# A change to a kernel

A Trainium2 kernel in raw Bass. Each change is traced through the code before it is run; then its result is given, and at the end why.

## The inputs

From the reference program:

~~~python
kernel_name = 'mk_conv_preact_d2_conv_nchw128_c6f1c3'
~~~

The reference program's inputs, by name, type and shape:

~~~text
x: float32 [104, 128, 16, 16]
L0_conv_w_in: float32 [384, 128]
L0_conv_b_in: float32 [384]
L0_conv_w_out: float32 [128, 128]
L0_conv_b_out: float32 [128]
L1_conv_w_down: float32 [128, 128, 9]
L1_conv_w_up: float32 [128, 128, 9]
L1_conv_w_right: float32 [128, 128, 9]
L1_conv_w_left: float32 [128, 128, 9]
~~~

## The kernel

This version passes the check below.

~~~python
from contextlib import ExitStack
import numpy as np
import concourse.bass as bass
from concourse import mybir
F32 = mybir.dt.float32
F32R = mybir.dt.float32r
ACT = mybir.ActivationFunctionType
ALU = mybir.AluOpType
AX = mybir.AxisListType
IMAGES, C, SIDE = 104, 128, 16
L = SIDE * SIDE
T = 26
B = IMAGES // T
HEADS = 4
DH = C // HEADS
SCALE = float(DH) ** -0.5
GROUP = C // 32
TAPS = 9
STEPS = SIDE - 1
QT = L // 128
UNITS = HEADS * QT
PARTS = 3 * DH
ROWS = PARTS + 2
W_Q, W_K, W_V, W_O, AVG, IDENT, BIAS = 0, 128, 256, 384, 512, 640, 768
B_Q, B_K, B_V, B_O = BIAS, BIAS + 1, BIAS + 2, BIAS + 3
SMALL = BIAS + 4
def neighbours():
    angles = [(0, 90), (0, -90)]
    for i in range(1, 4):
        angles += [(45 * j, -90 + 45 * i) for j in range(8)]
    angles = np.array(angles)
    d = np.abs(angles.reshape(T, 1, 2) - angles.reshape(1, T, 2))
    d = np.sum(np.minimum(d, 360 - d), axis=2)
    near = d == 45
    near[0, -8::2] = True
    near[-8::2, 0] = True
    near[1, 2:10:2] = True
    near[2:10:2, 1] = True
    return [[int(j) for j in np.argwhere(near[i]).reshape(-1)] for i in range(T)]
NEAR = neighbours()
def column(j, rings=(1, 2, 3)):
    return [2 + 8 * (i - 1) + j for i in rings]
ORDER = (column(1) + column(2, (2, 1, 3)) + column(0) + column(3) + column(7) + [0, 1]
         + column(4) + column(6, (1, 3, 2)) + column(5))
PREP = (column(1) + column(2, (2,)) + column(0, (2,)) + column(2, (1, 3)) + column(0, (1, 3)) + column(3)
        + [0, 1] + column(7) + column(4) + column(6) + column(5))
LEAD = 14
KEYS = [NEAR[m] for m in ORDER]
UNIT0 = [2 * sum(len(n) for n in KEYS[:p]) for p in range(T + 1)]
ALL_UNITS = UNIT0[T]
PAIRS = ALL_UNITS // 2
NEEDS = [max(PREP.index(m) for m in KEYS[p]) for p in range(T)]
LAST_USE = [max(p for p in range(T) if m in KEYS[p]) for m in range(T)]
assert sorted(ORDER) == sorted(PREP) == list(range(T))
for _j, _m in enumerate(PREP):
    assert LAST_USE[_m] < T + _j - LEAD
    assert _j - LEAD + 2 <= min(_p for _p in range(T) if _m in KEYS[_p]) - 2
PLACE = (list(range(4)) * T)[:20] + [0, 1, 2, 0, 1, 2]
PLACE_USES = [PLACE.count(k) for k in range(4)]
P_RING, S_RING = 4, 2
TILE = 4
def place_before(p):
    return max(q for q in range(-T, p) if PLACE[q % T] == PLACE[p])
def live(b, t):
    return not isinstance(b, int) or 0 <= b * T + t < IMAGES
def prepared(b, i):
    b, j = (b + 1, i - (T - LEAD)) if i >= T - LEAD else (b, i + LEAD)
    return (b, j) if not isinstance(b, int) or 0 <= b < B else None
def need(engine, semaphore, b, per_sample, count):
    if not isinstance(b, int):
        engine.wait_ge(semaphore, b * per_sample + count)
    elif b * per_sample + count > 0:
        engine.wait_ge(semaphore, b * per_sample + count)
def walk(engine, body):
    body(-1, range(8 * (T - LEAD - 1), 8 * T))
    body(0, range(8 * T))
    with engine.Fori(1, B - 1) as b:
        body(b, range(8 * T))
    body(B - 1, range(8 * T))
    body(B, range(20))
def build(nc, x, small, w_sweep, out):
    y_dram = nc.dram_tensor("y_after_attention", (IMAGES, C, L), F32, kind="Internal").ap()
    parts_dram = nc.dram_tensor("parts_of_k_and_q", (T, 4, C, L), F32, kind="Internal").ap()
    x_b = x.rearrange("(b t) c l -> b t c l", t=T)
    y_b = y_dram.rearrange("(b t) c l -> b t c l", t=T)
    x_all = x.rearrange("i c l -> c i l")
    y_all = y_dram.rearrange("i c l -> c i l")
    out_all = out.rearrange("i c l -> c i l")
    ctx = ExitStack()
    attention = ExitStack()
    with ctx:
        def sem(name):
            return ctx.enter_context(nc.semaphore(name))
        def sb(stack, name, shape, dt=F32):
            return stack.enter_context(nc.sbuf_tensor(name, shape, dt))
        cst = sb(ctx, "cst", [128, SMALL])
        stats = sb(ctx, "stats", [128, IMAGES, 6])
        work = sb(ctx, "work", [128, 5, IMAGES])
        norm = sb(ctx, "norm", [128, 2, IMAGES])
        out_bias = sb(ctx, "out_bias", [128, 1])
        ones = sb(ctx, "ones", [128, DH])
        kstack = sb(attention, "kstack", [128, T, HEADS, L], F32R)
        v = sb(attention, "v", [128, T, QT * C])
        probs = sb(attention, "probs", [128, P_RING, HEADS * L])
        sums = sb(attention, "sums", [128, S_RING, HEADS * L])
        qstack = sb(attention, "qstack", [128, 4, HEADS, L], F32R)
        x_k = sb(attention, "x_k", [128, 2, L])
        g = sb(attention, "g", [128, 2, L])
        kq = sb(attention, "kq", [128, 2, 2, L])
        parts = sb(attention, "parts", [128, 2, 4, L], F32R)
        x_t = sb(attention, "x_t", [128, 2, L])
        row_max = sb(attention, "row_max", [128, 2, UNITS, 2])
        neg_max = sb(attention, "neg_max", [128, UNITS])
        max_parts = sb(attention, "max_parts", [128, 2, 2 * UNITS], F32R)
        max_rows = sb(attention, "max_rows", [2 * UNITS, 2, 128], F32R)
        recip = sb(attention, "recip", [128, L])
        attn = sb(attention, "attn", [128, 2, L])
        y_t = sb(attention, "y_t", [128, 2, L])
        norm_b = sb(attention, "norm_b", [128, 2, T])
        attention.close()
        PI = 2 * T
        xs = [sb(ctx, f"xs{p}", [128, PI, SIDE, SIDE]) for p in range(2)]
        w_raw = sb(ctx, "w_raw", [128, 2, TAPS * C])
        w_hi = sb(ctx, "w_hi", [128, 4, TAPS * C], F32R)
        w_lo = sb(ctx, "w_lo", [128, 4, TAPS * C], F32R)
        row_hi = sb(ctx, "row_hi", [128, 2, SIDE * T], F32R)
        row_lo = sb(ctx, "row_lo", [128, 2, SIDE * T], F32R)
        y_back = sb(ctx, "y_back", [128, 2, 4 * L])
        ps_t = [ctx.enter_context(nc.psum_tensor(f"ps_t{i}", [128, 512], F32)) for i in range(3)]
        ps_m = [ctx.enter_context(nc.psum_tensor(f"ps_m{i}", [128, 512], F32)) for i in range(2)]
        ps_o = [ctx.enter_context(nc.psum_tensor(f"ps_o{i}", [128, 512], F32)) for i in range(2)]
        ps_x = ctx.enter_context(nc.psum_tensor("ps_x", [128, 512], F32))
        s_small = sem("small_loaded")
        s_const = sem("constants_set")
        s_pre = [sem(f"statistics_x_loaded{i}") for i in range(P_RING)]
        s_read = sem("statistics_x_read")
        s_link = sem("dve_step")
        s_mean = sem("channel_means_made")
        s_var = sem("channel_variances_made")
        s_veps = sem("group_variance_plus_eps_made")
        s_ob = sem("value_bias_projected")
        s_ob2 = sem("output_bias_made")
        s_avg = sem("group_average_made")
        s_rt = sem("square_root_made")
        s_norm = sem("norm_tables_made")
        s_normb = sem("norm_of_sample_ready")
        s_xk = [sem(f"x_to_prepare_loaded{i}") for i in range(2)]
        s_g = sem("g_made")
        s_kq = sem("k_and_q_projected")
        s_kqc = sem("k_and_q_copied")
        s_hi_p = sem("hi_parts_made")
        s_lo_p = sem("lo_parts_made")
        s_vp = sem("v_projected")
        s_v = sem("v_copied")
        s_wr = [sem(f"parts_written{i}") for i in range(2)]
        s_ks = [sem(f"keys_stacked{i}") for i in range(2)]
        s_xt = [sem(f"x_to_add_loaded{i}") for i in range(2)]
        s_qs = [sem(f"query_stacked{i}") for i in range(4)]
        s_ms = [sem(f"row_scores_made{i}") for i in range(2)]
        s_mr = [sem(f"row_max_made{i}") for i in range(2)]
        s_neg = sem("negative_max_made")
        s_mhi = sem("max_hi_made")
        s_mp = sem("max_parts_made")
        s_mt = sem("max_transposed")
        s_mc = sem("max_rows_copied")
        s_mk = [sem(f"max_stacked{i}") for i in range(2)]
        s_t = sem("scores_made")
        s_e = sem("exp_made")
        s_pv = sem("values_product_made")
        s_ps = sem("pair_summed")
        s_d = sem("row_sums_made")
        s_rc = sem("row_sums_inverted")
        s_n = sem("attention_divided")
        s_op = sem("output_projected")
        s_y = sem("y_made")
        s_st = sem("y_stats_made")
        s_ys = [sem(f"y_stored{i}") for i in range(2)]
        s_w = [sem(f"sweep_w_loaded{i}") for i in range(2)]
        s_whi = sem("sweep_w_hi_made")
        s_wsp = sem("sweep_w_split")
        s_yl = [sem(f"first_pair_y_loaded{i}") for i in range(2 * T // 4)]
        s_yl2 = sem("second_pair_y_loaded")
        s_xn = [sem(f"pair_normalised{i}") for i in range(2)]
        s_cv = [sem(f"conv_made{i}") for i in range(2)]
        s_new = [sem(f"new_row_made{i}") for i in range(2)]
        s_hi = [sem(f"row_hi_made{i}") for i in range(2)]
        s_lo = [sem(f"row_lo_made{i}") for i in range(2)]
        s_yb = [sem(f"y_reloaded{i}") for i in range(2)]
        s_yp = sem("pair_b_y_reloaded")
        s_fa = sem("first_pair_added")
        s_fb = sem("second_pair_added")
        s_out = sem("out_stored")
        HALF = T // 2
        FIRST_TILES = -(-T // TILE)
        TILES = IMAGES // TILE
        PG = PI // 4
        FINAL_SPLITS = 62
        FILL = 8 * (T - LEAD)
        def fill_tiles(b, s):
            if not isinstance(b, int) or b != -1 or s < FILL:
                return range(0)
            at = FIRST_TILES + 2 * (s - FILL) // 8
            return range(at, at + 1) if (s - FILL) % 4 == 0 and at < TILES else range(0)
        def filled(b, s):
            return isinstance(b, int) and b == -1 and s == 8 * T - 1
        block = ctx.enter_context(nc.Block())
        FIRST, REST, ALL = slice(0, T), slice(T, IMAGES), slice(0, IMAGES)
        def scores_until(p):
            return UNIT0[p % T + 1] + p // T * ALL_UNITS
        def store(queue, pair, k, added):
            queue.wait_ge(added, k + 1)
            queue.dma_start(out_all[:, pair * PI + 4 * k:pair * PI + 4 * k + 4, :],
                            xs[pair][:, 4 * k:4 * k + 4, :, :].rearrange("c i h w -> c i (h w)")
                            ).then_inc(s_out, 16)
        def parts_of(row, c):
            return row[:, c, :].rearrange("c (p i) -> c p i", i=T)
        def place(d, j):
            return j if d % 2 == 0 else j * -1 + STEPS
        def line(xp, c, d, at):
            one = xp[:, c * T:c * T + T, bass.ds(at, 1), :] if d < 2 else xp[:, c * T:c * T + T, :, bass.ds(at, 1)]
            return one.rearrange("c i a w -> c (a w) i") if d < 2 else one.rearrange("c i h a -> c (h a) i")
        @block.sync
        def _(sp):
            sp.dma_start(cst[:, :], small).then_inc(s_small, 16)
            def load_tile(n):
                if n >= P_RING:
                    sp.wait_ge(s_read, n - P_RING + 1)
                sp.dma_start(probs[:, n % P_RING, :].rearrange("c (i l) -> c i l", l=L),
                             x_all[:, TILE * n:TILE * n + TILE, :]).then_inc(s_pre[n % P_RING], 16)
            for n in range(FIRST_TILES):
                load_tile(n)
            def body(b, slots):
                for s in slots:
                    i, r = divmod(s, 8)
                    for n in fill_tiles(b, s):
                        load_tile(n)
                    if r == 0:
                        nxt = prepared(b, i + 1) if i + 1 < T else prepared(b + 1, 0)
                        if nxt:
                            bp, j = nxt
                            sp.dma_start(x_k[:, j % 2, :], x_b[bp][PREP[j], :, :]).then_inc(s_xk[j % 2], 16)
                        if live(b, i - 1):
                            db, p = divmod(i - 1, T)
                            if not prepared(b, i - 1):
                                need(sp, s_y, b + db, T, p - 1)
                            sp.dma_start(x_t[:, p % 2, :], x_b[b + db][ORDER[p], :, :]).then_inc(s_xt[p % 2], 16)
                    if r == 6 and prepared(b, i):
                        bp, j = prepared(b, i)
                        need(sp, s_lo_p, bp, T, j + 1)
                        sp.dma_start(parts_dram[PREP[j]].rearrange("k c l -> c k l"),
                                     parts[:, j % 2, :, :].bitcast(F32)).then_inc(s_wr[j % 2], 16)
                    before = prepared(b, i - 1)
                    if r == 7 and before:
                        bp, j = before
                        m = PREP[j]
                        need(sp, s_wr[j % 2], bp, 16 * HALF, 16 * (j // 2 + 1))
                        if not prepared(b, i):
                            need(sp, s_ks[j % 2], bp, 48 * HALF, 48 * (j // 2))
                        for row, part in enumerate((0, 1, 0)):
                            sp.dma_start(kstack[DH * row:DH * row + DH, m, :, :].bitcast(F32),
                                         parts_dram[m, part].rearrange("(h d) l -> d h l", d=DH)
                                         ).then_inc(s_ks[j % 2], 16)
                    if r == 5 and live(b, i + 3):
                        db, p = divmod(i + 3, T)
                        need(sp, s_t, b + db, 2 * ALL_UNITS, 2 * scores_until(place_before(p)))
                        for row, part in enumerate((2, 2, 3)):
                            sp.dma_start(qstack[DH * row:DH * row + DH, PLACE[p], :, :].bitcast(F32),
                                         parts_dram[ORDER[p], part].rearrange("(h d) l -> d h l", d=DH)
                                         ).then_inc(s_qs[PLACE[p]], 16)
            walk(sp, body)
            sp.wait_ge(s_st, IMAGES)
            for i in range(2):
                sp.wait_ge(s_ys[i], 16 * B * HALF)
            for d in range(2):
                sp.dma_start(w_raw[:, d, :], w_sweep[:, d, :]).then_inc(s_w[d], 16)
            for k in range(PG):
                sp.dma_start(xs[0][:, 4 * k:4 * k + 4, :, :].rearrange("c i h w -> c i (h w)"),
                             y_all[:, 4 * k:4 * k + 4, :]).then_inc(s_yl[k], 16)
            for d in range(2, 4):
                sp.wait_ge(s_wsp, d - 1)
                sp.dma_start(w_raw[:, d - 2, :], w_sweep[:, d, :]).then_inc(s_w[d - 2], 16)
            for k in range(PG):
                sp.dma_start(xs[1][:, 4 * k:4 * k + 4, :, :].rearrange("c i h w -> c i (h w)"),
                             y_all[:, PI + 4 * k:PI + 4 * k + 4, :]).then_inc(s_yl2, 16)
            for k in range(PG):
                if k >= 2:
                    sp.wait_ge(s_fa, k - 1)
                sp.dma_start(y_back[:, k % 2, :].rearrange("c (i l) -> c i l", l=L),
                             y_all[:, 4 * k:4 * k + 4, :]).then_inc(s_yb[k % 2], 16)
                if k >= 1:
                    store(sp, 0, k - 1, s_fa)
            store(sp, 0, PG - 1, s_fa)
            sp.wait_ge(s_out, 16 * PG)
            sp.dma_start(xs[0][:, :, :, :].rearrange("c i h w -> c i (h w)"),
                         y_all[:, PI:2 * PI, :]).then_inc(s_yp, 16)
            for k in range(PG):
                store(sp, 1, k, s_fb)
            sp.wait_ge(s_out, 16 * 2 * PG)
        @block.gpsimd
        def _(pool):
            pool.memset(ones[:, :], 1.0).then_inc(s_const, 1)
            pool.wait_ge(s_const, 1)
            pool.memset(kstack[PARTS:ROWS, :, :, :].bitcast(F32), 1.0).then_inc(s_const, 1)
            def body(b, slots):
                for s in slots:
                    i, r = divmod(s, 8)
                    if r == 5 and prepared(b, i):
                        bp, j = prepared(b, i)
                        need(pool, s_hi_p, bp, T, j + 1)
                        both = parts[:, j % 2, :, :].rearrange("c (a k) l -> c a k l", k=2)
                        nc.gpsimd.tensor_tensor(both[:, :, 1, :], kq[:, j % 2, :, :], both[:, :, 0, :].bitcast(F32),
                                                ALU.subtract).then_inc(s_lo_p, 1)
                    q, u = divmod(s - 2, 8)
                    if u % 2 == 0 and live(b, q) and u // 2 < len(KEYS[q % T]):
                        db, p = divmod(q, T)
                        n = UNIT0[p] // 2 + u // 2
                        need(pool, s_e, b + db, 2 * ALL_UNITS, 4 * n + 4)
                        need(pool, s_d, b + db, PAIRS, n - S_RING + 1)
                        nc.gpsimd.tensor_tensor(sums[:, n % S_RING, :], probs[:, 2 * n % P_RING, :],
                                                probs[:, (2 * n + 1) % P_RING, :], ALU.add).then_inc(s_ps, 1)
            walk(pool, body)
            pool.wait_ge(s_norm, 3)
            pool.wait_ge(s_yl2, 16 * PG)
            for i in range(PI):
                last = nc.gpsimd.tensor_scalar(xs[1][:, i, :, :], xs[1][:, i, :, :],
                                               norm[:, 0, PI + i:PI + i + 1], norm[:, 1, PI + i:PI + i + 1],
                                               ALU.mult, ALU.add)
            last.then_inc(s_xn[1], 1)
            for c in range(2):
                pool.wait_ge(s_lo[c], FINAL_SPLITS)
            for k in range(PG):
                pool.wait_ge(s_yb[k % 2], 16 * (k // 2 + 1))
                part = xs[0][:, 4 * k:4 * k + 4, :, :].rearrange("c i h w -> c (i h w)")
                nc.gpsimd.tensor_tensor(part, part, y_back[:, k % 2, :], ALU.add).then_inc(s_fa, 1)
        @block.scalar
        def _(act):
            def square_root(which, images):
                act.wait_ge(s_veps, which + 1)
                nc.scalar.activation(work[:, 3, images], work[:, 2, images], ACT.Sqrt).then_inc(s_rt, 1)
            square_root(0, FIRST)
            def body(b, slots):
                for s in slots:
                    i, r = divmod(s, 8)
                    if r == 4 and live(b, i + 1):
                        db, p = divmod(i + 1, T)
                        need(act, s_mc, b + db, T, p + 1)
                        for part in range(2):
                            act.dma_start(
                                qstack[PARTS + part:PARTS + part + 1, PLACE[p], :, :].bitcast(F32)
                                .rearrange("p h (k l) -> p (h k) l", l=128),
                                max_rows[UNITS * part:UNITS * part + UNITS, p % 2, :].bitcast(F32)
                            ).then_inc(s_mk[p % 2], 16)
                    if r == 4 and prepared(b, i):
                        bp, j = prepared(b, i)
                        need(act, s_kq, bp, T, j + 1)
                        need(act, s_lo_p, bp, T, j - 1)
                        for k, bias in enumerate((B_K, B_Q)):
                            nc.scalar.activation(kq[:, j % 2, k, :], ps_x[:, L * k:L * k + L], ACT.Identity,
                                                 bias=cst[:, bias:bias + 1]).then_inc(s_kqc, 1)
                        need(act, s_wr[j % 2], bp, 16 * HALF, 16 * (j // 2))
                        need(act, s_kqc, bp, 2 * T, 2 * j + 2)
                        both = parts[:, j % 2, :, :].rearrange("c (a k) l -> c a k l", k=2)
                        nc.scalar.activation(both[:, :, 0, :], kq[:, j % 2, :, :], ACT.Copy).then_inc(s_hi_p, 1)
                    if live(b, i) and i < T and r < 2 * len(KEYS[i]):
                        n = UNIT0[i] + r
                        for half in range(2):
                            need(act, s_t, b, 2 * ALL_UNITS, 2 * n + half + 1)
                            if half == 0:
                                need(act, s_pv, b, ALL_UNITS, n - P_RING + 1)
                                need(act, s_ps, b, PAIRS, (n - P_RING) // 2 + 1)
                            nc.scalar.activation(probs[:, n % P_RING, 512 * half:512 * half + 512],
                                                 ps_t[(2 * n + half) % 3][:, :], ACT.Exp,
                                                 scale=SCALE).then_inc(s_e, 1)
                    if r == 5 and prepared(b, i):
                        bp, j = prepared(b, i)
                        need(act, s_vp, bp, T, j + 1)
                        need(act, s_pv, bp - 1, ALL_UNITS, UNIT0[LAST_USE[PREP[j]] + 1])
                        nc.scalar.activation(v[:, PREP[j], :], ps_x[:, 0:QT * C], ACT.Copy).then_inc(s_v, 1)
                    if r == 2 and live(b, i - 2):
                        db, p = divmod(i - 2, T)
                        need(act, s_y, b + db, T, p + 1)
                        act.dma_start(y_b[b + db][ORDER[p], :, :], y_t[:, p % 2, :]).then_inc(s_ys[p % 2], 16)
                    if filled(b, s):
                        square_root(1, REST)
            walk(act, body)
            square_root(2, ALL)
            for pair in range(2):
                done, splits = 4 * STEPS * pair, FINAL_SPLITS * pair
                for d in range(4):
                    if d % 2 == 0:
                        if d == 0:
                            act.wait_ge(s_xn[pair], 1)
                        for c in range(2):
                            if splits:
                                act.wait_ge(s_lo[c], splits)
                            nc.scalar.activation(parts_of(row_hi, c), line(xs[pair], c, d, 0),
                                                 ACT.Copy).then_inc(s_hi[c], 1)
                        splits += 1
                    with act.Fori(1, STEPS + 1) as j:
                        for c in range(2):
                            act.wait_ge(s_new[c], j + done)
                            nc.scalar.activation(parts_of(row_hi, c), line(xs[pair], c, d, place(d, j)),
                                                 ACT.Copy).then_inc(s_hi[c], 1)
                    done += STEPS
                    splits += STEPS
        @block.vector
        def _(dve):
            vec = nc.vector
            links = [0]
            def link(ins):
                links[0] += 1
                ins.then_inc(s_link, 1)
                dve.wait_ge(s_link, links[0])
            def norm_tables(which, images):
                mean, var, t2, root, scratch = (work[:, i, images] for i in range(5))
                stat = [stats[:, images, k] for k in range(6)]
                scale, bias = norm[:, 0, images], norm[:, 1, images]
                link(vec.tensor_tensor(t2, stat[1], stat[4], ALU.subtract))
                link(vec.tensor_scalar(scratch, t2, 0.5, None, ALU.mult))
                link(vec.tensor_tensor(t2, scratch, scratch, ALU.mult))
                link(vec.tensor_tensor(var, stat[2], stat[5], ALU.add))
                link(vec.scalar_tensor_tensor(var, var, 1.0 / L, t2, ALU.mult, ALU.add))
                link(vec.tensor_tensor(scratch, stat[1], stat[4], ALU.add))
                vec.tensor_scalar(mean, scratch, 0.5, None, ALU.mult).then_inc(s_mean, 1)
                dve.wait_ge(s_avg, 2 * which + 1)
                link(vec.tensor_tensor(t2, mean, ps_x[:, images], ALU.subtract))
                link(vec.tensor_tensor(scratch, t2, t2, ALU.mult))
                link(vec.tensor_scalar(bias, ps_x[:, images], -1.0, None, ALU.mult))
                vec.tensor_tensor(var, scratch, var, ALU.add).then_inc(s_var, 1)
                dve.wait_ge(s_avg, 2 * which + 2)
                vec.tensor_scalar(t2, ps_x[:, slice(images.start + 128, images.stop + 128)], 1e-5, None,
                                  ALU.add).then_inc(s_veps, 1)
                dve.wait_ge(s_rt, which + 1)
                link(vec.reciprocal(scale, root))
                link(vec.tensor_tensor(scratch, scale, scale, ALU.mult))
                link(vec.tensor_tensor(scratch, scratch, t2, ALU.mult))
                link(vec.tensor_scalar(scratch, scratch, -0.5, 1.5, ALU.mult, ALU.add))
                link(vec.tensor_tensor(scale, scale, scratch, ALU.mult))
                vec.tensor_tensor(bias, bias, scale, ALU.mult).then_inc(s_norm, 1)
                dve.wait_ge(s_norm, which + 1)
            def read_tile(n):
                dve.wait_ge(s_pre[n % P_RING], 16 * (n // P_RING + 1))
                for k in range(TILE):
                    last = vec.bn_stats(stats[:, TILE * n + k, :], probs[:, n % P_RING, L * k:L * k + L])
                last.then_inc(s_read, 1)
            for n in range(FIRST_TILES):
                read_tile(n)
            dve.wait_ge(s_read, FIRST_TILES)
            dve.wait_ge(s_small, 16)
            dve.wait_ge(s_ob, 1)
            vec.tensor_scalar(out_bias[:, :], ps_x[:, 256:257], cst[:, B_O:B_O + 1], None, ALU.add).then_inc(s_ob2, 1)
            norm_tables(0, FIRST)
            def body(b, slots):
                def row_maxima(p, db, w):
                    for half in range(2):
                        n = len(KEYS[p][2 * half:2 * half + 2])
                        need(dve, s_ms[half], b + db, T * UNITS, UNITS * p + w + 1)
                        vec.tensor_reduce(row_max[:, p % 2, w, half:half + 1], ps_m[half][:, 0:n * L],
                                          AX.X, ALU.max).then_inc(s_mr[half], 1)
                def invert(p, db, piece):
                    part = slice(L // 4 * piece, L // 4 * piece + L // 4)
                    if piece == 0:
                        need(dve, s_d, b + db, PAIRS, UNIT0[p + 1] // 2)
                        need(dve, s_n, b + db, T, p)
                    vec.reciprocal(recip[:, part], ps_o[p % 2][:, L + part.start:L + part.stop]).then_inc(s_rc, 1)
                for s in slots:
                    i, r = divmod(s, 8)
                    prep = prepared(b, i)
                    for n in fill_tiles(b, s - 12):
                        read_tile(n)
                    if r == 3 and live(b, i + 1):
                        db, p = divmod(i + 1, T)
                        need(dve, s_mt, b + db, T, p + 1)
                        need(dve, s_mk[p % 2], b + db, 32 * HALF, 32 * (p // 2))
                        vec.tensor_copy(max_rows[:, p % 2, :], ps_x[0:2 * UNITS, 0:128]).then_inc(s_mc, 1)
                    q, w = divmod(s + 14, 8)
                    if live(b, q):
                        db, p = divmod(q, T)
                        row_maxima(p, db, w)
                        if w == UNITS - 1:
                            for half in range(2):
                                need(dve, s_mr[half], b + db, T * UNITS, UNITS * (p + 1))
                            vec.tensor_reduce(neg_max[:, :], row_max[:, p % 2, :, :], AX.X, ALU.max,
                                              negate=True).then_inc(s_neg, 1)
                            need(dve, s_mt, b + db, T, p - 1)
                            need(dve, s_neg, b + db, T, p + 1)
                            vec.tensor_copy(max_parts[:, p % 2, 0:UNITS], neg_max[:, :]).then_inc(s_mhi, 1)
                            need(dve, s_mhi, b + db, T, p + 1)
                            vec.tensor_tensor(max_parts[:, p % 2, UNITS:2 * UNITS], neg_max[:, :],
                                              max_parts[:, p % 2, 0:UNITS].bitcast(F32),
                                              ALU.subtract).then_inc(s_mp, 1)
                    if r == 1 and live(b, i - 2):
                        db, p = divmod(i - 2, T)
                        need(dve, s_op, b + db, T, p + 1)
                        need(dve, s_xt[p % 2], b + db, 16 * HALF, 16 * (p // 2 + 1))
                        need(dve, s_ys[p % 2], b + db, 16 * HALF, 16 * (p // 2))
                        vec.scalar_tensor_tensor(y_t[:, p % 2, :], ps_x[:, 0:L], out_bias[:, 0:1],
                                                 x_t[:, p % 2, :], ALU.add, ALU.add).then_inc(s_y, 1)
                    if r == 2 and prep:
                        bp, j = prep
                        m = PREP[j]
                        if j == 0:
                            vec.tensor_copy(norm_b[:, :, :], norm[:, :, bass.ds(bp * T, T)]).then_inc(s_normb, 1)
                            need(dve, s_normb, bp, 1, 1)
                        need(dve, s_xk[j % 2], bp, 16 * HALF, 16 * (j // 2 + 1))
                        need(dve, s_vp, bp, T, j - 1)
                        vec.tensor_scalar(g[:, j % 2, :], x_k[:, j % 2, :], norm_b[:, 0, m:m + 1],
                                          norm_b[:, 1, m:m + 1], ALU.mult, ALU.add).then_inc(s_g, 1)
                    if r == 2 and live(b, i - 2):
                        db, p = divmod(i - 2, T)
                        need(dve, s_y, b + db, T, p + 1)
                        vec.bn_stats(stats[:, bass.ds((b + db) * T + ORDER[p], 1), :].rearrange("c a k -> c (a k)"),
                                     y_t[:, p % 2, :]).then_inc(s_st, 1)
                    if 3 <= r < 7 and live(b, i - 1):
                        db, p = divmod(i - 1, T)
                        invert(p, db, r - 3)
                    if r == 7 and live(b, i - 1):
                        db, p = divmod(i - 1, T)
                        need(dve, s_rc, b + db, 4 * T, 4 * p + 4)
                        need(dve, s_op, b + db, T, p - 1)
                        vec.tensor_tensor(attn[:, p % 2, :], ps_o[p % 2][:, 0:L], recip[:, :],
                                          ALU.mult).then_inc(s_n, 1)
                    if filled(b, s):
                        dve.wait_ge(s_read, TILES)
                        norm_tables(1, REST)
            walk(dve, body)
            dve.wait_ge(s_st, IMAGES)
            norm_tables(2, ALL)
            for i in range(2):
                dve.wait_ge(s_ys[i], 16 * B * HALF)
            def split_weights(d):
                dve.wait_ge(s_w[d % 2], 16 * (d // 2 + 1))
                vec.tensor_copy(w_hi[:, d, :], w_raw[:, d % 2, :]).then_inc(s_whi, 1)
                dve.wait_ge(s_whi, d + 1)
                vec.tensor_tensor(w_lo[:, d, :], w_raw[:, d % 2, :], w_hi[:, d, :].bitcast(F32),
                                  ALU.subtract).then_inc(s_wsp, 1)
            split_weights(0)
            split_weights(1)
            for k in range(PG):
                dve.wait_ge(s_yl[k], 16)
                for i in range(4 * k, 4 * k + 4):
                    last = vec.tensor_scalar(xs[0][:, i, :, :], xs[0][:, i, :, :],
                                             norm[:, 0, i:i + 1], norm[:, 1, i:i + 1], ALU.mult, ALU.add)
            last.then_inc(s_xn[0], 1)
            for pair in range(2):
                done, splits = 4 * STEPS * pair, FINAL_SPLITS * pair
                def row_parts(c, d, at, count):
                    dve.wait_ge(s_hi[c], count)
                    vec.tensor_tensor(parts_of(row_lo, c), line(xs[pair], c, d, at),
                                      parts_of(row_hi, c).bitcast(F32), ALU.subtract).then_inc(s_lo[c], 1)
                for d in range(4):
                    if d % 2 == 0:
                        splits += 1
                        for c in range(2):
                            row_parts(c, d, 0, splits)
                    with dve.Fori(1, STEPS + 1) as j:
                        at = dve.snap(place(d, j))
                        for c in range(2):
                            dve.wait_ge(s_cv[c], j + done)
                            now = line(xs[pair], c, d, at)
                            vec.scalar_tensor_tensor(now, ps_t[c][:, 0:SIDE * T].rearrange("c (p i) -> c p i", i=T),
                                                     0.0, now, ALU.max, ALU.add).then_inc(s_new[c], 1)
                            row_parts(c, d, at, j + splits)
                    if pair == 0 and d == 0:
                        split_weights(2)
                        split_weights(3)
                    done += STEPS
                    splits += STEPS
            for c in range(2):
                dve.wait_ge(s_lo[c], 2 * FINAL_SPLITS)
            dve.wait_ge(s_yp, 16)
            for k in range(PG):
                part = xs[1][:, 4 * k:4 * k + 4, :, :].rearrange("c i h w -> c (i h w)")
                back = xs[0][:, 4 * k:4 * k + 4, :, :].rearrange("c i h w -> c (i h w)")
                vec.tensor_tensor(part, part, back, ALU.add).then_inc(s_fb, 1)
        @block.tensor
        def _(pe):
            mm = nc.tensor.matmul
            def group_averages(which, images):
                pe.wait_ge(s_mean, which + 1)
                mm(ps_x[:, images], cst[:, AVG:AVG + 128], work[:, 0, images], start=True, stop=True).then_inc(s_avg, 1)
                pe.wait_ge(s_var, which + 1)
                mm(ps_x[:, slice(images.start + 128, images.stop + 128)], cst[:, AVG:AVG + 128],
                   work[:, 1, images], start=True, stop=True).then_inc(s_avg, 1)
            pe.wait_ge(s_small, 16)
            mm(ps_x[:, 256:257], cst[:, W_O:W_O + 128], cst[:, B_V:B_V + 1], start=True, stop=True).then_inc(s_ob, 1)
            pe.wait_ge(s_ob2, 1)
            group_averages(0, FIRST)
            pe.wait_ge(s_const, 2)
            def body(b, slots):
                for s in slots:
                    i, r = divmod(s, 8)
                    prep = prepared(b, i)
                    q, w = divmod(s + 14, 8)
                    if live(b, q):
                        db, p = divmod(q, T)
                        h, qt = divmod(w, QT)
                        if w == 0:
                            for k in range(2):
                                need(pe, s_ks[k], b + db, 48 * HALF, 48 * ((NEEDS[p] - k) // 2 + 1))
                            need(pe, s_qs[PLACE[p]], b + db, 48 * PLACE_USES[PLACE[p]],
                                 48 * PLACE[:p + 1].count(PLACE[p]))
                        for half in range(2):
                            need(pe, s_mr[half], b + db, T * UNITS, UNITS * p + w)
                            for k, m in enumerate(KEYS[p][2 * half:2 * half + 2]):
                                last = mm(ps_m[half][:, L * k:L * k + L],
                                          qstack[0:PARTS, PLACE[p], h, 128 * qt:128 * qt + 128],
                                          kstack[0:PARTS, m, h, :], start=True, stop=True)
                            last.then_inc(s_ms[half], 1)
                    if live(b, i) and i < T and r < 2 * len(KEYS[i]):
                        n = UNIT0[i] + r
                        m, kt = KEYS[i][r // 2], r % 2
                        if r == 0:
                            need(pe, s_mk[i % 2], b, 32 * HALF, 32 * (i // 2 + 1))
                        for half in range(2):
                            need(pe, s_e, b, 2 * ALL_UNITS, 2 * n + half - 2)
                            for k in range(2):
                                last = mm(ps_t[(2 * n + half) % 3][:, L * k:L * k + L],
                                          kstack[0:ROWS, m, 2 * half + k, 128 * kt:128 * kt + 128],
                                          qstack[0:ROWS, PLACE[i], 2 * half + k, :], start=True, stop=True)
                            last.then_inc(s_t, 1)
                    q, u = divmod(s - 1, 8)
                    if live(b, q) and q < T and u < 2 * len(KEYS[q % T]):
                        db, p = divmod(q, T)
                        n = UNIT0[p] + u
                        m, kt = KEYS[p][u // 2], u % 2
                        if u == 0:
                            need(pe, s_n, b + db, T, p - 1)
                            need(pe, s_v, b + db, T, NEEDS[p] + 1)
                        need(pe, s_e, b + db, 2 * ALL_UNITS, 2 * n + 2)
                        for h in range(HEADS):
                            last = mm(ps_o[p % 2][DH * h:DH * h + DH, 0:L],
                                      v[:, m, C * kt + DH * h:C * kt + DH * h + DH],
                                      probs[:, n % P_RING, L * h:L * h + L],
                                      start=(u == 0), stop=(u == 2 * len(KEYS[p]) - 1), skip_group_check=True)
                        last.then_inc(s_pv, 1)
                    q, u = divmod(s - 4, 8)
                    if u % 2 == 0 and live(b, q) and u // 2 < len(KEYS[q % T]):
                        db, p = divmod(q, T)
                        n = UNIT0[p] // 2 + u // 2
                        need(pe, s_ps, b + db, PAIRS, n + 1)
                        for h in range(HEADS):
                            last = mm(ps_o[p % 2][DH * h:DH * h + DH, L:2 * L], ones[:, :],
                                      sums[:, n % S_RING, L * h:L * h + L],
                                      start=False, stop=(u // 2 == len(KEYS[p]) - 1), skip_group_check=True)
                        last.then_inc(s_d, 1)
                    if r == 0 and live(b, i - 2):
                        db, p = divmod(i - 2, T)
                        bank_read(b, i)
                        need(pe, s_n, b + db, T, p + 1)
                        mm(ps_x[:, 0:L], cst[:, W_O:W_O + 128], attn[:, p % 2, :], start=True, stop=True).then_inc(s_op, 1)
                    if r == 2 and live(b, i + 1):
                        db, p = divmod(i + 1, T)
                        if live(b, i - 2):
                            need(pe, s_y, b, T, i - 1)
                        else:
                            bank_read(b, i)
                        need(pe, s_mp, b + db, T, p + 1)
                        mm(ps_x[0:2 * UNITS, 0:128], max_parts[:, p % 2, :].bitcast(F32),
                           cst[:, IDENT:IDENT + 128], start=True, stop=True).then_inc(s_mt, 1)
                    if r == 3 and prep:
                        bp, j = prep
                        if live(b, i + 1):
                            db, p = divmod(i + 1, T)
                            need(pe, s_mc, b + db, T, p + 1)
                        else:
                            bank_read(b, i)
                        need(pe, s_ks[(j - 1) % 2], bp, 48 * HALF, 48 * ((j - 1) // 2))
                        need(pe, s_g, bp, T, j + 1)
                        mm(ps_x[:, 0:L], cst[:, W_K:W_K + 128], g[:, j % 2, :], start=True, stop=True)
                        mm(ps_x[:, L:2 * L], cst[:, W_Q:W_Q + 128], g[:, j % 2, :],
                           start=True, stop=True).then_inc(s_kq, 1)
                    if r == 5 and prep:
                        bp, j = prep
                        need(pe, s_kqc, bp, 2 * T, 2 * j + 2)
                        for kt in range(QT):
                            last = mm(ps_x[:, C * kt:C * kt + C], g[:, j % 2, 128 * kt:128 * kt + 128],
                                      cst[:, W_V:W_V + 128], start=True, stop=True)
                        last.then_inc(s_vp, 1)
                    if filled(b, s):
                        pe.wait_ge(s_v, LEAD)
                        group_averages(1, REST)
            def bank_read(b, i):
                if prepared(b, i - 1):
                    bp, j = prepared(b, i - 1)
                    need(pe, s_v, bp, T, j + 1)
                elif live(b, i):
                    need(pe, s_mc, b, T, i + 1)
            walk(pe, body)
            group_averages(2, ALL)
            for pair in range(2):
                done, splits = 0, FINAL_SPLITS * pair
                for d in range(4):
                    if pair == 0:
                        pe.wait_ge(s_wsp, d + 1)
                    if d % 2 == 0:
                        splits += 1
                    with pe.Fori(0, STEPS) as j:
                        for c in range(2):
                            pe.wait_ge(s_lo[c], j + splits)
                            taps = sorted(range(TAPS), key=lambda k: abs(k - TAPS // 2))
                            for k in taps:
                                shift = k - TAPS // 2
                                lo, hi = max(0, -shift) * T, (SIDE - max(0, shift)) * T
                                for w, row in ((w_hi, row_hi), (w_lo, row_hi), (w_hi, row_lo)):
                                    last = mm(ps_t[c][:, lo:hi], w[:, d, C * k:C * k + C],
                                              row[:, c, lo + shift * T:hi + shift * T],
                                              start=(k == taps[0] and w is w_hi and row is row_hi),
                                              stop=(k == taps[-1] and row is row_lo))
                            last.then_inc(s_cv[c], 1)
                    splits += STEPS
def kernel(x, L0_conv_w_in, L0_conv_b_in, L0_conv_w_out, L0_conv_b_out,
           L1_conv_w_down, L1_conv_w_up, L1_conv_w_right, L1_conv_w_left):
    import concourse.bacc as _bacc
    from concourse.bass_utils import run_bass_kernel_spmd as _run
    w_in = np.asarray(L0_conv_w_in)
    average = np.kron(np.eye(C // GROUP, dtype=np.float32), np.full((GROUP, GROUP), 1.0 / GROUP, np.float32))
    small = np.concatenate(
        [w_in[C * i:C * i + C].T for i in range(3)]
        + [np.asarray(L0_conv_w_out).T, average, np.eye(128, dtype=np.float32),
           np.asarray(L0_conv_b_in).reshape(3, C).T, np.asarray(L0_conv_b_out).reshape(C, 1)], axis=1)
    sweeps = np.stack([np.asarray(w) for w in (L1_conv_w_down, L1_conv_w_up, L1_conv_w_right, L1_conv_w_left)])
    arrays = {
        "x_dram": np.ascontiguousarray(np.asarray(x).reshape(IMAGES, C, L)),
        "small_dram": np.ascontiguousarray(small),
        "sweep_dram": np.ascontiguousarray(sweeps.transpose(2, 0, 3, 1).reshape(C, 4, TAPS * C)),
    }
    nc = _bacc.Bacc("TRN2", target_bir_lowering=False, num_devices=1)
    args = [nc.dram_tensor(name, a.shape, F32, kind="ExternalInput").ap() for name, a in arrays.items()]
    out = nc.dram_tensor("out_dram", (IMAGES, C, L), F32, kind="ExternalOutput").ap()
    build(nc, *args, out)
    r = _run(nc, [arrays], core_ids=[0])
    return r.results[0]["out_dram"].reshape(IMAGES, C, SIDE, SIDE)
~~~

## The check

Each version is built for the chip and then run in the instruction-level simulator with its race detector on. The run must end, and the outputs must be finite and agree with the reference within bounds. A version can fail by a data race, a semaphore race, a deadlock, NaN or inf, wrong values, a read of memory that it has not written, or a refusal by the build. The simulator fills memory that was never written with NaN and refuses most reads of bytes that still belong to an earlier tile.

## Change 1, to the kernel above

~~~diff
--- before.py
+++ after.py
@@ -197,12 +197,18 @@
         FINAL_SPLITS = 62
         FILL = 8 * (T - LEAD)
         def fill_tiles(b, s):
-            if not isinstance(b, int) or b != -1 or s < FILL:
+            if not filling(b) or s < FILL:
                 return range(0)
             at = FIRST_TILES + 2 * (s - FILL) // 8
             return range(at, at + 1) if (s - FILL) % 4 == 0 and at < TILES else range(0)
+        def filling(b):
+            return isinstance(b, int) and b == -1
+        def kq_bank(b, j):
+            return ps_t[2] if filling(b) and j % 2 else ps_x
+        def v_bank(b, j):
+            return ps_t[j % 2] if filling(b) else ps_x
         def filled(b, s):
-            return isinstance(b, int) and b == -1 and s == 8 * T - 1
+            return filling(b) and s == 8 * T - 1
         block = ctx.enter_context(nc.Block())
         FIRST, REST, ALL = slice(0, T), slice(T, IMAGES), slice(0, IMAGES)
         def scores_until(p):
@@ -229,16 +235,23 @@
                              x_all[:, TILE * n:TILE * n + TILE, :]).then_inc(s_pre[n % P_RING], 16)
             for n in range(FIRST_TILES):
                 load_tile(n)
+            def load_x(b, j):
+                sp.dma_start(x_k[:, j % 2, :], x_b[b][PREP[j], :, :]).then_inc(s_xk[j % 2], 16)
+            load_x(0, 0)
+            load_x(0, 1)
             def body(b, slots):
                 for s in slots:
                     i, r = divmod(s, 8)
                     for n in fill_tiles(b, s):
                         load_tile(n)
+                    if r == 3 and filling(b) and prepared(b, i):
+                        bp, j = prepared(b, i)
+                        sp.wait_ge(s_g, j + 1)
+                        load_x(bp, j + 2)
                     if r == 0:
                         nxt = prepared(b, i + 1) if i + 1 < T else prepared(b + 1, 0)
-                        if nxt:
-                            bp, j = nxt
-                            sp.dma_start(x_k[:, j % 2, :], x_b[bp][PREP[j], :, :]).then_inc(s_xk[j % 2], 16)
+                        if nxt and nxt[1] > LEAD + 1 or nxt and not (isinstance(b, int) and b <= 0):
+                            load_x(*nxt)
                         if live(b, i - 1):
                             db, p = divmod(i - 1, T)
                             if not prepared(b, i - 1):
@@ -355,7 +368,7 @@
                         need(act, s_kq, bp, T, j + 1)
                         need(act, s_lo_p, bp, T, j - 1)
                         for k, bias in enumerate((B_K, B_Q)):
-                            nc.scalar.activation(kq[:, j % 2, k, :], ps_x[:, L * k:L * k + L], ACT.Identity,
+                            nc.scalar.activation(kq[:, j % 2, k, :], kq_bank(b, j)[:, L * k:L * k + L], ACT.Identity,
                                                  bias=cst[:, bias:bias + 1]).then_inc(s_kqc, 1)
                         need(act, s_wr[j % 2], bp, 16 * HALF, 16 * (j // 2))
                         need(act, s_kqc, bp, 2 * T, 2 * j + 2)
@@ -375,7 +388,7 @@
                         bp, j = prepared(b, i)
                         need(act, s_vp, bp, T, j + 1)
                         need(act, s_pv, bp - 1, ALL_UNITS, UNIT0[LAST_USE[PREP[j]] + 1])
-                        nc.scalar.activation(v[:, PREP[j], :], ps_x[:, 0:QT * C], ACT.Copy).then_inc(s_v, 1)
+                        nc.scalar.activation(v[:, PREP[j], :], v_bank(b, j)[:, 0:QT * C], ACT.Copy).then_inc(s_v, 1)
                     if r == 2 and live(b, i - 2):
                         db, p = divmod(i - 2, T)
                         need(act, s_y, b + db, T, p + 1)
@@ -587,6 +600,13 @@
             pe.wait_ge(s_ob2, 1)
             group_averages(0, FIRST)
             pe.wait_ge(s_const, 2)
+            def row_scores(b, p, w, half):
+                h, qt = divmod(w, QT)
+                need(pe, s_mr[half], b, T * UNITS, UNITS * p + w)
+                for k, m in enumerate(KEYS[p][2 * half:2 * half + 2]):
+                    last = mm(ps_m[half][:, L * k:L * k + L], qstack[0:PARTS, PLACE[p], h, 128 * qt:128 * qt + 128],
+                              kstack[0:PARTS, m, h, :], start=True, stop=True)
+                last.then_inc(s_ms[half], 1)
             def body(b, slots):
                 for s in slots:
                     i, r = divmod(s, 8)
@@ -594,19 +614,12 @@
                     q, w = divmod(s + 14, 8)
                     if live(b, q):
                         db, p = divmod(q, T)
-                        h, qt = divmod(w, QT)
                         if w == 0:
                             for k in range(2):
                                 need(pe, s_ks[k], b + db, 48 * HALF, 48 * ((NEEDS[p] - k) // 2 + 1))
                             need(pe, s_qs[PLACE[p]], b + db, 48 * PLACE_USES[PLACE[p]],
                                  48 * PLACE[:p + 1].count(PLACE[p]))
-                        for half in range(2):
-                            need(pe, s_mr[half], b + db, T * UNITS, UNITS * p + w)
-                            for k, m in enumerate(KEYS[p][2 * half:2 * half + 2]):
-                                last = mm(ps_m[half][:, L * k:L * k + L],
-                                          qstack[0:PARTS, PLACE[p], h, 128 * qt:128 * qt + 128],
-                                          kstack[0:PARTS, m, h, :], start=True, stop=True)
-                            last.then_inc(s_ms[half], 1)
+                        row_scores(b + db, p, w, 0)
                     if live(b, i) and i < T and r < 2 * len(KEYS[i]):
                         n = UNIT0[i] + r
                         m, kt = KEYS[i][r // 2], r % 2
@@ -619,6 +632,10 @@
                                           kstack[0:ROWS, m, 2 * half + k, 128 * kt:128 * kt + 128],
                                           qstack[0:ROWS, PLACE[i], 2 * half + k, :], start=True, stop=True)
                             last.then_inc(s_t, 1)
+                    q, w = divmod(s + 14, 8)
+                    if live(b, q):
+                        db, p = divmod(q, T)
+                        row_scores(b + db, p, w, 1)
                     q, u = divmod(s - 1, 8)
                     if live(b, q) and q < T and u < 2 * len(KEYS[q % T]):
                         db, p = divmod(q, T)
@@ -660,21 +677,28 @@
                            cst[:, IDENT:IDENT + 128], start=True, stop=True).then_inc(s_mt, 1)
                     if r == 3 and prep:
                         bp, j = prep
-                        if live(b, i + 1):
+                        if filling(b):
+                            need(pe, s_kqc, bp, 2 * T, 2 * j - 2)
+                        elif live(b, i + 1):
                             db, p = divmod(i + 1, T)
                             need(pe, s_mc, b + db, T, p + 1)
                         else:
                             bank_read(b, i)
                         need(pe, s_ks[(j - 1) % 2], bp, 48 * HALF, 48 * ((j - 1) // 2))
                         need(pe, s_g, bp, T, j + 1)
-                        mm(ps_x[:, 0:L], cst[:, W_K:W_K + 128], g[:, j % 2, :], start=True, stop=True)
-                        mm(ps_x[:, L:2 * L], cst[:, W_Q:W_Q + 128], g[:, j % 2, :],
+                        bank = kq_bank(b, j)
+                        mm(bank[:, 0:L], cst[:, W_K:W_K + 128], g[:, j % 2, :], start=True, stop=True)
+                        mm(bank[:, L:2 * L], cst[:, W_Q:W_Q + 128], g[:, j % 2, :],
                            start=True, stop=True).then_inc(s_kq, 1)
                     if r == 5 and prep:
                         bp, j = prep
-                        need(pe, s_kqc, bp, 2 * T, 2 * j + 2)
+                        if filling(b):
+                            need(pe, s_v, bp, T, j - 1)
+                        else:
+                            need(pe, s_kqc, bp, 2 * T, 2 * j + 2)
+                        bank = v_bank(b, j)
                         for kt in range(QT):
-                            last = mm(ps_x[:, C * kt:C * kt + C], g[:, j % 2, 128 * kt:128 * kt + 128],
+                            last = mm(bank[:, C * kt:C * kt + C], g[:, j % 2, 128 * kt:128 * kt + 128],
                                       cst[:, W_V:W_V + 128], start=True, stop=True)
                         last.then_inc(s_vp, 1)
                     if filled(b, s):
~~~

### Trace

1. Hunks in order.
- `fill_tiles`/`filled` are rewritten over the new `filling(b)`. New `kq_bank` and `v_bank` pick `ps_t[2]`/`ps_x` and `ps_t[j % 2]` during the fill.
- SP: `load_x` is added. Two loads come before the walk, one per fill sample at `r == 3` after `s_g`, and the `r == 0` load gets a new condition. This touches `x_k` and `s_xk`.
- ACT: the K/Q copy and the V copy read the chosen banks.
- PE: `row_scores` is split out, and half 1 moves behind the score matmuls (`ps_m[1]`, `s_ms[1]`, `s_mr[1]`).
- PE: the K/Q and V projections write the chosen banks, with new fill waits on `s_kqc` and `s_v`.

2. Ranges. T = 26, LEAD = 14, B = 4, HALF = 13. `body(-1, ...)` runs slots 88..207, so i = 11..25. `prepared(-1, 11)` gives b = -1 and is dropped; i = 12..25 gives (0, 0)..(0, 13). In b = 0, i = 0..11 gives (0, 14)..(0, 25) and i = 12..25 gives (1, 0)..(1, 13).

3. SP loads in the fill. Loads (0,0) and (0,1) are issued up front. At `r == 3` with j = 0..13, `sp.wait_ge(s_g, j + 1)` and then `load_x(bp, j + 2)` issue (0,2)..(0,15). Is slot `x_k[:, j % 2]` still being read? `s_g` at j + 1 means g of sample j has been computed, so its reader is finished. Two loads on one `s_xk` semaphore are also ordered, because DVE waited for load j before that g. This closes with the `s_g` wait.

4. K/Q banks in the fill. Sample j writes `ps_x` (even) or `ps_t[2]` (odd) after `need(pe, s_kqc, bp, 2 * T, 2 * j - 2)`. For j = 2 that is 2: both copies of sample 0 are done. For j = 13 it is 24, and the copies of sample 11 end at 24. At j = 0 nothing is waited on, yet `s_g >= 1` follows the DVE reads of `ps_x` in `norm_tables(0, FIRST)`, which end with a wait on `s_norm`. No overlap.

5. V banks. Sample j writes `ps_t[j % 2]` after `s_v >= j - 1`, so V of j - 2 has been copied. `g` is reused only after `s_vp >= j - 1`, and PE issues K/Q of a sample before its V. Ordered.

6. End of the fill. At i = 25, r = 2, PE transposes maxima of p = 0 into `ps_x` after `bank_read`, which asks `s_v >= 13`. The K/Q copy of j = 12 out of `ps_x` precedes that on ACT, with `need(act, s_kqc, ..., 2 * j + 2)` between. K/Q of j = 13 no longer waits on `s_mc`, but it goes to `ps_t[2]`.
   Can `group_averages(1, REST)` overwrite `ps_x` while DVE reads it for `s_mc`? PE waits `s_v >= 14`; ACT makes that at slot 205, after waiting `s_mc >= 1` at slot 204. Closed transitively.

7. First scores in b = 0. They write `ps_t[0..2]` with no `s_e` wait. V of 12 and 13 and K/Q of 13 last used those banks; `pe.wait_ge(s_v, LEAD)` at slot 207 covers all three.

8. `row_scores` half 1 after the scores. The key and query waits at `w == 0` still stand ahead of half 0. The scores wait on `s_e` at 2n + half - 2, which comes from earlier units, and on `s_mk`, which ACT issues at r = 4 of the previous sample. DVE's `s_ms[1]` wait in the same slot depends on those earlier items and on `s_mr[1]` of the previous unit. No cycle is seen.

9. The `r == 0` load condition: `nxt and nxt[1] > LEAD + 1 or nxt and not (isinstance(b, int) and b <= 0)`. By hand:
- b = -1: nxt is (0, 0)..(0, 13), then (0, 14) at i = 25. All are skipped, since they were loaded in step 3.
- b = 0, i = 0: nxt = (0, 15), skipped, already loaded.
- b = 0, i = 1..10: nxt = (0, 16)..(0, 25). 16 > 15, so all ten are loaded.
- b = 0, i = 11: nxt = `prepared(0, 12)` = (1, 0). 0 > 15 is false; b is the int 0, so `not (True and True)` is false. Not loaded.
- b = 0, i = 12..24: (1, 1)..(1, 13) are skipped likewise. At i = 25, `prepared(1, 0)` = (1, 14) is skipped too.

   Is there another place that loads them? The `r == 3` load needs `filling(b)`, which holds only at b = -1. The loop from b = 1 begins with nxt = (1, 15). So (1, 0)..(1, 14) are never loaded anywhere.

10. Consequence. Batch 0 gives 2 + 14 + 10 = 26 loads, 13 per semaphore, so each `s_xk` stands at 208. At b = 0, i = 12, r = 2 DVE runs `need(dve, s_xk[j % 2], bp, 16 * HALF, 16 * (j // 2 + 1))` with bp = 1, j = 0, that is `wait_ge(s_xk[0], 208 + 16 = 224)`.
   Could SP run ahead into b = 1 and raise the count with (1, 16)? At b = 0, i = 12, r = 6 SP waits `need(sp, s_lo_p, 1, 26, 1)` = 27. The 27th `s_lo_p` needs the hi part, which needs K/Q of (1, 0), which needs `s_g >= 27`, which is the instruction behind the stuck DVE wait. SP cannot pass, and DVE, PE and ACT stop behind it.

11. Weighing. The fill's new banks and waits trace clean up to batch 0's last preparation, so no earlier race stands ahead. The missing loads of batch 1 are certain on every schedule: DVE waits for 224 on a semaphore that stops at 208 while SP waits for DVE's result. The forecast is a deadlock in the first full batch, around slot 98 of b = 0.

Verdict before the run: it deadlocks (chance of passing: 3 in 100).

### Result

The version deadlocked.

~~~text
DeadlockException: Deadlock detected!
simulate(): machine quiescent with 6 timeline(s) still parked — deadlock:
  Core 0: DVE waits for SP, SP waits for PL, PL waits for ACT, ACT waits for DVE.
  The program has branches, so an instruction said to be still to come may never run.
  Core 0: DVE is stuck at I-10558 (EventSemaphore, just before kernel.py:520): x_to_prepare_loaded0 (Sem117) is 208 and must be >= 224. SP I-561 (DMACopy, kernel.py:239) would add 16, but comes 125 instructions after I-366, where SP is stuck; 17 more instructions would add to it.
  Core 0: SP is stuck at I-366 (DMACopy, kernel.py:263): lo_parts_made (Sem123) is 26 and must be >= 27. PL I-1678 (TensorTensor, kernel.py:324) would add 1, but PL is stuck at it; 51 more instructions would add to it.
  Core 0: PL is stuck at I-1678 (TensorTensor, kernel.py:324): hi_parts_made (Sem122) is 26 and must be >= 27. ACT I-3890 (Activation, kernel.py:376) would add 1, but comes 6 instructions after I-3882, where ACT is stuck; 51 more instructions would add to it.
  Core 0: ACT is stuck at I-3882 (DMACopy, kernel.py:361): max_rows_copied (Sem144) is 13 and must be >= 14. DVE I-10564 (TensorCopy, kernel.py:488) would add 1, but comes 4 instructions after I-10558, where DVE is stuck; 64 more instructions would add to it.
  Core 0: PE is stuck at I-17967 (EventSemaphore, just before kernel.py:690): max_rows_copied (Sem144) is 13 and must be >= 14. DVE I-10564 (TensorCopy, kernel.py:488) would add 1, but comes 4 instructions after I-10558, where DVE is stuck; 64 more instructions would add to it.
~~~

## Trying a fix

Step 9 of the trace found this: the `r == 0` condition drops (1, 0) to (1, 14). As step 10 counts, `x_to_prepare_loaded0` stays at 208 and DVE needs 224. A repair must test the batch being loaded, `nxt[0]`, and skip only (0, 0) to (0, 15).

~~~diff
--- before.py
+++ after.py
@@ -251,5 +251,5 @@
                     if r == 0:
                         nxt = prepared(b, i + 1) if i + 1 < T else prepared(b + 1, 0)
-                        if nxt and nxt[1] > LEAD + 1 or nxt and not (isinstance(b, int) and b <= 0):
+                        if nxt and not (isinstance(nxt[0], int) and nxt[0] == 0 and nxt[1] <= LEAD + 1):
                             load_x(*nxt)
                         if live(b, i - 1):
~~~

The fill still loads (0, 0) to (0, 15). The `r == 0` load now takes (0, 16) to (0, 25), then every sample of batches 1 to 3, so each `s_xk` gains 208 per batch. Load (1, 0) reuses the slot of (0, 24), whose reader finished before SP's `s_lo_p` wait in the previous sample. The remaining risk is a fault in later batches, where only the order of the second `row_scores` half changed. That order traces clean. Chance of passing: 92 in 100.

The patched version passed the check.

The pass confirms that the sixteen early loads plus the restored `r == 0` loads meet every wait, in the simulator; the patched version was not run on a chip. The patch cures the fault and gives up no overlap and no part of the change. The cause's "must test the batch being loaded" is too strong: skipping the load for b = -1 and for b = 0 with i = 0 selects the same samples.

## Why change 1 failed

The load that stays at `r == 0` has to supply exactly the samples that the moved loads leave out. `prepared` runs `LEAD` samples ahead of the walk, so within one pass its batch changes, and the walk's `b` alone does not say which batch a load belongs to. Before the change, the plain `if nxt:` made one load for every prepared sample.

A chip would hang too (not run): the code's waits cannot be met, and the Trainium skill's page "Debugging Trainium Hangs" names unsatisfiable semaphore waits as a cause.

The trace in hindsight. The forecast of a deadlock was right, and steps 9 and 10 decided it. Step 10's chain is coarser than the run: PE and ACT stand first at `max_rows_copied`, ahead of the K/Q projection and its copy. The deadlock tests nothing later than this point. The patched version's pass supports the closings of steps 3 to 8 on the new banks, the fill waits and the moved `row_scores`, in the simulator only.

To carry over. When some loads of a pipelined walk are moved earlier, list by hand which (batch, sample) pairs the remaining load site still issues, above all where the preparation index wraps into the next batch. Compare the resulting semaphore total with the first wait of that next batch.
